# Vision layer with gamma-weighted attention, selective scan and routed expert feed-forward

A Trainium2 kernel in raw Bass, and a series of changes to it. Each change is traced through the code, then its result is given.

The kernel walks four images through a software pipeline of phases with 16 steps each. In one phase the head of the next image (folded attention products and projections), the state scan of the current image and the tail of earlier images (output projection, layer norms, routed feed-forward) run side by side. The tensor engine writes products into the PSUM tensors `work` and `tail`, and the scalar and vector engines read them out. Each use of these tensors has a running number: the pairs `work_full`/`work_read` and `tail_full`/`tail_read` count products and readings, so that a half of `work`, or the whole of `tail`, is overwritten only after it was read. The scan passes from `ub` and `decay` through the vector engine's `h` and Pool's `hc` to transposes that accumulate in `acc_y`, with further semaphores guarding the rotating slots.

## The inputs

The reference program's inputs, by name, type and shape:

~~~text
x: float32 [4, 1, 1024, 64]
L0_tok_d_gamma_batched: float32 [1024, 1024]
L0_tok_Wq: float32 [64, 64]
L0_tok_bq: float32 [64]
L0_tok_Wk: float32 [64, 64]
L0_tok_bk: float32 [64]
L0_tok_Wv: float32 [64, 64]
L0_tok_bv: float32 [64]
L0_tok_Wo: float32 [64, 64]
L0_tok_bo: float32 [64]
L0_tok_prelu_a: float32 []
L0_attn_W_in: float32 [64, 256]
L0_attn_b_in: float32 [256]
L0_attn_W_conv: float32 [128, 128]
L0_attn_b_conv: float32 [128]
L0_attn_A_log: float32 [128, 16]
L0_attn_W_bc: float32 [128, 32]
L0_attn_b_bc: float32 [32]
L0_attn_W_dt: float32 [128, 128]
L0_attn_b_dt: float32 [128]
L0_attn_W_out: float32 [128, 64]
L0_attn_b_out: float32 [64]
L0_ffn_route_id: int32 [64]
L0_ffn_Wi: float32 [128, 64]
L0_ffn_bi: float32 [128]
L0_ffn_Wr: float32 [2, 16, 128, 128]
L0_ffn_br: float32 [2, 16, 128]
L0_ffn_Ws: float32 [2, 1, 128, 128]
L0_ffn_bs: float32 [2, 1, 128]
L0_ffn_Wo: float32 [64, 128]
L0_ffn_bo: float32 [64]
~~~

## The kernel

This version passes the check below.

~~~python
from contextlib import ExitStack
import concourse.bass as bass
from concourse import mybir
F32 = mybir.dt.float32
BF16 = mybir.dt.bfloat16
I32 = mybir.dt.int32
ALU = mybir.AluOpType
ACT = mybir.ActivationFunctionType
AX = mybir.AxisListType
P = 128
IMAGES = 4
T = 1024
D = 64
INNER = 128
STATES = 16
HID = 128
EXPERTS = 16
LAYERS = 2
HALF = T // 2
TILES = T // P
GROUPS = 64
GROUPS_IMG = GROUPS // IMAGES
GROUP = T // GROUPS_IMG
STEPS = STATES
EPS = 1e-5
USE_Q, USE_S, USE_CONV, USE_GATE, USE_BC, USE_DT = 0, 2, 18, 20, 22, 24
WORK_USES = 26
SCORES = []
for _count in (0, 2, 2, 2, 2, 2, 2, 2, 2, 0, 0, 0, 0, 0, 0, 0):
    _first = sum(len(x) for x in SCORES)
    SCORES.append(range(_first, _first + _count))
USE_YT, USE_OUT1, USE_X1, USE_H1, USE_F0, USE_L1, USE_L2, USE_OUT2 = 0, 2, 3, 4, 5, 7, 9, 11
TAIL_USES = 12
TAIL_SETUP = 2
EARLY, LATE = 0, 1
TAIL_AT = {
    (2, LATE): USE_YT, (3, LATE): USE_YT + 1, (4, LATE): USE_OUT1, (5, LATE): USE_X1, (9, LATE): USE_H1,
    (11, LATE): USE_F0, (12, LATE): USE_F0 + 1, (13, LATE): USE_L1, (14, LATE): USE_L1 + 1,
    (15, LATE): USE_L2, (16, LATE): USE_L2 + 1, (17, LATE): USE_OUT2,
}
LN_AT = (6, 18)
LAST_STEPS = LN_AT[1] + 4
PACK = [
    ("wqb", P), ("wkb", P), ("wvb", P), ("wo_tok", D), ("w_main_t", 2 * D), ("w_conv", INNER), ("b_main", 1),
    ("b_conv", 1), ("bo_tok", 1), ("prelu_a", 1), ("a_log", STATES),
    ("ident", P), ("w_gate", 2 * INNER), ("b_gate", 1), ("w_bc", 4 * 2 * STATES), ("b_bc", 1),
    ("w_dt", INNER), ("b_dt", 1), ("w_out", D), ("b_out", 1), ("w_i", HID), ("b_i", 1),
    ("w_o", D), ("b_o", D), ("b_r", LAYERS * HID), ("b_s", LAYERS), ("w_s", LAYERS * HID), ("expert", 1),
]
PACK_AT = {}
PACK_COLS = 0
for _name, _cols in PACK:
    PACK_AT[_name] = (PACK_COLS, _cols)
    PACK_COLS += _cols
PACK_FIRST = PACK_AT["ident"][0]
def vit_layer(nc, xT, gammaT, packed, routed_w, route, out):
    with ExitStack() as ctx:
        def sb(name, shape, dt=F32):
            return ctx.enter_context(nc.sbuf_tensor(name, shape, dt))
        def ps(name, shape):
            return ctx.enter_context(nc.psum_tensor(name, shape, F32))
        def sem(name):
            return ctx.enter_context(nc.semaphore(name))
        pack = sb("pack", [P, PACK_COLS])
        gam = sb("gam", [P, TILES, T])
        expert_w = sb("expert_w", [P, LAYERS, EXPERTS + 1, HID])
        group_w = sb("group_w", [P, GROUPS_IMG, LAYERS, HID])
        sel = sb("sel", [P, STATES, P], BF16)
        wvo = sb("wvo", [P, D])
        wqk = sb("wqk", [P, P])
        w_mc = sb("w_mc", [P, 2, INNER])
        b_mc = sb("b_mc", [P, 1])
        neg_a = sb("neg_a", [P, STATES])
        route_i = sb("route_i", [EXPERTS, GROUPS], I32)
        route_f = sb("route_f", [EXPERTS, GROUPS])
        onehot = sb("onehot", [EXPERTS, GROUPS])
        route_ok = sb("route_ok", [1, 2, GROUPS])
        route_x = sb("route_x", [1, GROUPS], I32)
        group_b = sb("group_b", [P, LAYERS, GROUPS])
        ln_s = sb("ln_s", [P, 5, TILES])
        x_in = sb("x_in", [P, T])
        qT = sb("qT", [P, T])
        sp_pos = sb("sp_pos", [P, T])
        v_sb = sb("v_sb", [P, TILES, D])
        mixed = sb("mixed", [P, 2, T])
        pre = sb("pre", [P, 2, HALF])
        hT = sb("hT", [P, 2, HALF])
        bc = mixed[:, 0, :]
        xc = mixed[:, 1, :]
        gate = sb("gate", [P, 2, T])
        bc3 = sb("bc3", [P, 2, T], BF16)
        delta = sb("delta", [P, 2, T])
        u = sb("u", [P, 2, T])
        decay = sb("decay", [P, 2, T])
        ub = sb("ub", [P, 2, T])
        h = sb("h", [P, 3, T])
        c_row = sb("c_row", [P, 4, T])
        hc = sb("hc", [P, 2, T])
        y_t = sb("y_t", [P, T])
        h1T = y_t[:, 0:HALF]
        ln_x = sb("ln_x", [P, HALF])
        ln_q = sb("ln_q", [P, HALF])
        h1 = sb("h1", [P, HALF])
        h1b = sb("h1b", [P, HALF])
        f = sb("f", [P, T])
        yg = f
        res = ln_q
        acc_y = ps("acc_y", [P, T])
        b_row = ps("b_row", [P, T])
        work = ps("work", [P, T])
        acc_r = ps("acc_r", [P, HALF])
        tail = ps("tail", [P, HALF])
        c_dram = nc.dram_tensor("c_dram", (IMAGES, STATES, T), F32, kind="Internal").ap()
        def const(name, rows=P, row0=0):
            at, cols = PACK_AT[name]
            return pack[row0:row0 + rows, at:at + cols]
        ident = const("ident")
        w_bc4 = const("w_bc")
        s_pack = sem("first_constants_loaded")
        s_pack2 = sem("constants_loaded")
        s_gam = [sem(f"gamma_loaded_{j}") for j in range(TILES)]
        s_x = sem("x_loaded")
        s_route = sem("route_loaded")
        s_rw = sem("expert_weights_loaded")
        s_ones = sem("ones_row_set")
        s_sel0 = sem("selector_zeroed")
        s_sel = sem("selector_ready")
        s_wvo = sem("folded_weights_ready")
        s_mc0 = sem("conv_weights_zeroed")
        s_ea = sem("exp_a_ready")
        s_na = sem("neg_a_ready")
        s_rt = sem("route_steps")
        s_gb = sem("group_bias_ready")
        s_ws = sem("shared_weights_ready")
        s_cw = sem("combined_weights_ready")
        s_gw = [sem(f"group_weights_loaded_{g}") for g in range(2)]
        work_full = sem("work_full")
        work_read = sem("work_read")
        tail_full = sem("tail_full")
        tail_read = sem("tail_read")
        v_full = sem("v_full")
        v_ready = sem("v_ready")
        gv_done = sem("mixed_used")
        prelu_part = sem("prelu_parts")
        h_ready = sem("h_ready")
        bc_hi = sem("bc_high_ready")
        bc_rest = sem("bc_rest_ready")
        bc_mid = sem("bc_middle_ready")
        bc_rest2 = sem("bc_rest2_ready")
        bc_split = sem("bc_split_ready")
        c_stored = sem("c_stored")
        sp_step = sem("softplus_steps")
        sp_pos_ready = sem("softplus_positive_ready")
        delta_ready = sem("delta_ready")
        u_ready = sem("u_ready")
        b_ready = sem("b_row_ready")
        decay_ready = sem("decay_ready")
        ub_ready = sem("ub_ready")
        scan_done = sem("scan_done")
        c_loaded = [sem(f"c_row_loaded_{i}") for i in range(4)]
        hc_ready = sem("hc_ready")
        hc_used = sem("hc_used")
        y_read = sem("y_read")
        ln_sum = sem("ln_sum")
        ln_cent = sem("ln_centred")
        ln_sq = sem("ln_squared")
        ln_var = sem("ln_variance")
        ln_std = sem("ln_variance_eps")
        ln_log = sem("ln_log_steps")
        ln_pow = sem("ln_scale_ready")
        ln_out = sem("ln_out")
        h1b_ready = sem("h1_with_bias")
        stored = sem("out_stored")
        PHASES = range(-1, IMAGES + 2)
        def last_steps(p, n):
            return [(b, m) for b, m in ((p - 2, n + STEPS), (p - 1, n)) if 0 <= b < IMAGES and m < LAST_STEPS]
        def step_of(p, n):
            head = p + 1 if p + 1 < IMAGES else None
            scan = p if 0 <= p < IMAGES else None
            return head, scan, last_steps(p, n), STEPS * p + n
        def work_use(image, use):
            return WORK_USES * image + use
        def tail_use(image, use):
            return TAIL_SETUP + TAIL_USES * image + use
        def tail_to_read(n, half_step):
            return TAIL_AT.get((n, EARLY) if half_step == LATE else (n - 1, LATE))
        def bcast(ap, shape):
            return ap.unsqueeze(2).broadcast_to(shape)
        block = ctx.enter_context(nc.Block())
        @block.sync
        def _(sp):
            sp.dma_start(x_in[0:D, :], xT[0]).then_inc(s_x, 16)
            sp.dma_start(gam[:, 0, :], gammaT[0:P, :]).then_inc(s_gam[0], 16)
            for j in range(1, TILES):
                sp.dma_start(gam[:, j, :], gammaT[j * P:(j + 1) * P, :]).then_inc(s_gam[j], 16)
            sp.dma_start(expert_w[:, :, 0:EXPERTS, :], routed_w).then_inc(s_rw, 16)
            def load_c(k):
                b, n = k // STEPS, k % STEPS
                if n == 0:
                    sp.wait_ge(c_stored, 16 * (b + 1))
                if k >= 4:
                    sp.wait_ge(hc_ready, k - 3)
                sp.dma_start(c_row[:, k % 4, :], c_dram[b, n, :].partition_broadcast(P)).then_inc(c_loaded[k % 4], 16)
            def load_group(b, g):
                if b >= 1:
                    sp.wait_ge(tail_full, tail_use(b - 1, USE_L2 + g // 8) + 1)
                e = sp.value_load(route_x[0:1, GROUPS_IMG * b + g:GROUPS_IMG * b + g + 1],
                                  min_val=0, max_val=EXPERTS)
                sp.dma_start(group_w[:, g, :, :].unsqueeze(2), expert_w[:, :, bass.ds(e, 1), :])\
                    .then_inc(s_gw[g // 8], 16)
            for p in PHASES:
                for n in range(STEPS):
                    head, scan, last, k = step_of(p, n)
                    if head is not None and n == 11 and head + 1 < IMAGES:
                        sp.wait_ge(work_full, work_use(head, USE_CONV))
                        sp.dma_start(x_in[0:D, :], xT[head + 1]).then_inc(s_x, 16)
                    if head is not None and n == 14:
                        sp.wait_ge(work_read, work_use(head, USE_BC) + 2)
                        sp.dma_start(c_dram[head], mixed[STATES:2 * STATES, 0, :]).then_inc(c_stored, 16)
                    for ahead in {13: (), 14: (k + 2, k + 3)}.get(n, (k + 3,)):
                        if 0 <= ahead < STEPS * IMAGES:
                            load_c(ahead)
                    for b, m in last:
                        if m < 8:
                            if b == 0 and m == 0:
                                sp.wait_ge(s_rt, 5)
                                sp.wait_ge(s_cw, 3)
                            load_group(b, 2 * m)
                            load_group(b, 2 * m + 1)
                        if m == LN_AT[1] + 3:
                            sp.wait_ge(ln_out, 2 * b + 2)
                            for i in range(2):
                                sp.dma_start(out[b, i * HALF:(i + 1) * HALF, :].rearrange("(c t) d -> t c d", t=P),
                                             res[:, :].rearrange("p (c i d) -> p i c d", d=D, i=2)[:, i, :, :])\
                                    .then_inc(stored, 16)
            sp.wait_ge(stored, 32 * IMAGES)
        @block.tensor
        def _(pe):
            pe.wait_ge(s_pack, 16)
            nc.tensor.matmul(tail[:, 0:D], const("wvb", D), const("wo_tok", D), start=True, stop=True)
            nc.tensor.matmul(tail[:, D:D + P], const("wqb", D), const("wkb", D), start=True, stop=True)
            nc.tensor.matmul(tail[:, 192:192 + INNER], const("w_main_t"), const("w_conv"), start=True, stop=True)
            nc.tensor.matmul(tail[:, 320:321], const("w_conv"), const("b_main"), start=True, stop=True)\
                .then_inc(tail_full, 1)
            def begin_work(image, use):
                if work_use(image, use) >= 2:
                    pe.wait_ge(work_read, work_use(image, use) - 1)
            def begin_tail(image, use):
                pe.wait_ge(tail_read, tail_use(image, use))
            def project(image, use, weights, moving):
                for i in range(2):
                    begin_work(image, use + i)
                    nc.tensor.matmul(work[:, i * HALF:(i + 1) * HALF], weights, moving[:, i * HALF:(i + 1) * HALF],
                                     start=True, stop=True).then_inc(work_full, 1)
            def states_in(k):
                b, n = k // STEPS, k % STEPS
                if n == 0:
                    pe.wait_ge(bc_split, b + 1)
                    if b == 0:
                        pe.wait_ge(s_sel, 1)
                if k:
                    pe.wait_ge(ub_ready, k)
                for i in range(2):
                    mm = nc.tensor.matmul(b_row[:, i * HALF:(i + 1) * HALF], sel[:, n, :],
                                          bc3[:, b % 2, i * HALF:(i + 1) * HALF], start=True, stop=True)
                mm.then_inc(b_ready, 1)
            def states_out(k):
                b, n = k // STEPS, k % STEPS
                pe.wait_ge(hc_ready, k + 1)
                if n == 0 and b:
                    pe.wait_ge(y_read, b)
                for c in range(TILES):
                    mm = nc.tensor.matmul(acc_y[:, c * P:(c + 1) * P], hc[:, k % 2, c * P:(c + 1) * P], ident,
                                          start=(n == 0 and c % 4 == 0), stop=(n == STATES - 1), is_transpose=True,
                                          skip_group_check=True)
                mm.then_inc(hc_used, 1)
            def queries(b):
                pe.wait_ge(s_x, 16 * (b + 1))
                if b == 0:
                    pe.wait_ge(s_ones, 2)
                    pe.wait_ge(s_wvo, 5)
                project(b, USE_Q, wqk[:, :], x_in)
            def values(b):
                if b:
                    pe.wait_ge(prelu_part, 2 * b)
                for c in range(TILES):
                    mm = nc.tensor.matmul(acc_r[:, c * D:(c + 1) * D], x_in[:, c * P:(c + 1) * P],
                                          wvo[:, :], start=True, stop=True)
                mm.then_inc(v_full, 1)
            def head_part(b, n):
                for unit in SCORES[n - 1] if n else ():
                    j = unit // 2
                    if unit % 2 == 0:
                        continue
                    pe.wait_ge(work_read, work_use(b, USE_S + unit) + 1)
                    if j == 0:
                        pe.wait_ge(v_ready, b + 1)
                    for i in range(2):
                        mm = nc.tensor.matmul(acc_r[D * i:D * i + D, :], v_sb[:, j, :],
                                              mixed[:, j % 2, i * HALF:(i + 1) * HALF],
                                              start=(j == 0), stop=(j == TILES - 1), skip_group_check=True)
                    mm.then_inc(gv_done, 1)
            def scores(b, n):
                for unit in SCORES[n + 1] if n + 1 < STEPS else ():
                    j, i = unit // 2, unit % 2
                    begin_work(b, USE_S + unit)
                    if unit == 0:
                        pe.wait_ge(work_read, work_use(b, USE_S))
                    nc.tensor.matmul(work[:, i * HALF:(i + 1) * HALF], x_in[:, j * P:(j + 1) * P],
                                     qT[:, i * HALF:(i + 1) * HALF], start=True, stop=True).then_inc(work_full, 1)
                if n == 10:
                    gate_product(b)
                if n == 11:
                    pe.wait_ge(work_read, work_use(b, USE_CONV) + 2)
                    project(b, USE_BC, const("w_bc"), xc)
            def from_h(b, use, weights):
                for i in range(2):
                    begin_work(b, use + i)
                    nc.tensor.matmul(work[:, i * HALF:(i + 1) * HALF], weights(i), hT[:, b % 2, :],
                                     start=True, stop=True).then_inc(work_full, 1)
            def gate_product(b):
                if b == 0:
                    pe.wait_ge(s_pack2, 16)
                from_h(b, USE_GATE, lambda i: const("w_gate")[:, i * INNER:(i + 1) * INNER])
            def head_early(b, n):
                if n == 10:
                    pe.wait_ge(h_ready, b + 1)
                    from_h(b, USE_CONV, lambda i: w_mc[:, i, :])
                if n == 12:
                    project(b, USE_DT, const("w_dt"), xc)
            def last_part(b, n, half_step):
                use = TAIL_AT.get((n, half_step))
                if use is None:
                    return
                begin_tail(b, use)
                if use in (USE_YT, USE_YT + 1):
                    i = use - USE_YT
                    pe.wait_ge(y_read, b + 1)
                    for c in range(4 * i, 4 * i + 4):
                        mm = nc.tensor.transpose(tail[:, (c % 4) * P:(c % 4 + 1) * P], y_t[:, c * P:(c + 1) * P], ident)
                elif use == USE_OUT1:
                    pe.wait_ge(tail_read, tail_use(b, USE_YT) + 2)
                    for i in range(2):
                        mm = nc.tensor.matmul(tail[D * i:D * i + D, :], const("w_out"), yg[:, i * HALF:(i + 1) * HALF],
                                              start=True, stop=True, skip_group_check=True)
                elif use == USE_X1:
                    pe.wait_ge(tail_read, tail_use(b, USE_OUT1) + 1)
                    for c in range(TILES // 2):
                        mm = nc.tensor.transpose(tail[:, c * P:(c + 1) * P], yg[:, c * P:(c + 1) * P], ident)
                elif use == USE_H1:
                    pe.wait_ge(ln_out, 2 * b + 1)
                    for c in range(TILES // 2):
                        mm = nc.tensor.transpose(tail[:, c * P:(c + 1) * P], h1[:, c * P:(c + 1) * P], ident)
                elif use in (USE_F0, USE_F0 + 1):
                    i = use - USE_F0
                    mm = nc.tensor.matmul(tail[:, :], const("w_i", D, D * i), h1T[D * i:D * i + D, :],
                                          start=True, stop=True)
                elif use in (USE_L1, USE_L1 + 1, USE_L2, USE_L2 + 1):
                    layer, i = (use - USE_L1) // 2, (use - USE_L1) % 2
                    if layer == 0:
                        pe.wait_ge(s_gw[i], 16 * 8 * (b + 1))
                    for g in range(8 * i, 8 * i + 8):
                        mm = nc.tensor.matmul(tail[:, (g % 8) * GROUP:(g % 8 + 1) * GROUP], group_w[:, g, layer, :],
                                              f[:, g * GROUP:(g + 1) * GROUP], start=True, stop=True)
                elif use == USE_OUT2:
                    for c in range(TILES):
                        at = (2 * (c % 4) + c // 4) * D
                        mm = nc.tensor.matmul(tail[:, at:at + D], f[:, c * P:(c + 1) * P], const("w_o"),
                                              start=True, stop=True)
                mm.then_inc(tail_full, 1)
            queries(0)
            values(0)
            for p in PHASES:
                for n in range(STEPS):
                    head, scan, last, k = step_of(p, n)
                    if 0 <= k + 1 < STEPS * IMAGES:
                        states_in(k + 1)
                    for b, m in last:
                        last_part(b, m, EARLY)
                    if head is not None:
                        head_early(head, n)
                    if 0 <= k - 2 < STEPS * IMAGES:
                        states_out(k - 2)
                    if head is not None:
                        head_part(head, n)
                    for b, m in last:
                        last_part(b, m, LATE)
                    if head is not None:
                        scores(head, n)
                    if n == STEPS - 2 and p + 2 < IMAGES:
                        queries(p + 2)
                    if n == STEPS - 1 and p + 2 < IMAGES:
                        values(p + 2)
                    if p == -1 and n == 13:
                        pe.wait_ge(s_rt, 2)
                        pe.wait_ge(tail_read, 1)
                        for layer in range(LAYERS):
                            mm = nc.tensor.matmul(tail[:, layer * GROUPS:(layer + 1) * GROUPS],
                                                  const("b_r", EXPERTS)[:, layer * HID:(layer + 1) * HID],
                                                  onehot[:, :], start=True, stop=True)
                        mm.then_inc(tail_full, 1)
        @block.scalar
        def _(act):
            act.dma_start(pack[:, 0:PACK_FIRST], packed[:, 0:PACK_FIRST]).then_inc(s_pack, 16)
            act.dma_start(pack[:, PACK_FIRST:], packed[:, PACK_FIRST:]).then_inc(s_pack2, 16)
            act.preload_act_table_set("natural_log_exp_and_others")
            act.dma_start(route_i[:, :], route.partition_broadcast(EXPERTS)).then_inc(s_route, 16)
            act.wait_ge(s_pack, 16)
            nc.scalar.activation(neg_a[:, :], const("a_log"), ACT.Exp).then_inc(s_ea, 1)
            def decay_of(k):
                b, n = k // STEPS, k % STEPS
                if n == 0:
                    act.wait_ge(delta_ready, b + 1)
                    if b == 0:
                        act.wait_ge(s_na, 1)
                if k >= 2:
                    act.wait_ge(scan_done, k - 1)
                nc.scalar.activation(decay[:, k % 2, :], delta[:, b % 2, :], ACT.Exp, scale=neg_a[:, n:n + 1])\
                    .then_inc(decay_ready, 1)
            def halves(b, use, dst, func, **kw):
                for i in range(2):
                    act.wait_ge(work_full, work_use(b, use + i) + 1)
                    nc.scalar.activation(dst[:, i * HALF:(i + 1) * HALF], work[:, i * HALF:(i + 1) * HALF], func, **kw)\
                        .then_inc(work_read, 1)
            def gates(b):
                if b >= 2:
                    act.wait_ge(tail_read, tail_use(b - 2, USE_YT + 1) + 1)
                halves(b, USE_GATE, gate[:, b % 2, :], ACT.Silu, bias=const("b_gate"))
                act.preload_act_table_set("natural_log_exp_and_others")
            def queries(b):
                if b:
                    act.wait_ge(bc_split, b)
                halves(b, USE_Q, qT, ACT.Copy)
            def head_part(b, n):
                if n == 0:
                    act.wait_ge(v_full, b + 1)
                    nc.scalar.activation(v_sb[:, :, :], acc_r[:, :].rearrange("p (c d) -> p c d", d=D), ACT.Copy)\
                        .then_inc(v_ready, 1)
                if n == 10:
                    if b == 0:
                        act.wait_ge(s_wvo, 5)
                        act.wait_ge(s_pack2, 16)
                    halves(b, USE_CONV, xc, ACT.Silu, bias=b_mc[:, :])
                if n == 12:
                    act.wait_ge(work_read, work_use(b, USE_BC) + 2)
                    if b >= 2:
                        act.wait_ge(b_ready, STEPS * (b - 1))
                    nc.scalar.activation(bc3[:, b % 2, :], bc, ACT.Copy).then_inc(bc_hi, 1)
                if n == 13:
                    act.wait_ge(bc_rest, b + 1)
                    nc.scalar.activation(bc3[D:P, b % 2, :], qT[D:P, :], ACT.Copy).then_inc(bc_mid, 1)
                    if b >= 2:
                        act.wait_ge(decay_ready, STEPS * (b - 1))
                    for i in range(2):
                        act.wait_ge(sp_pos_ready, 2 * b + i + 1)
                        at = slice(i * HALF, (i + 1) * HALF)
                        nc.scalar.activation(delta[:, b % 2, at], work[:, at], ACT.Abs, bias=const("b_dt"))\
                            .then_inc(work_read, 1)
                    act.wait_ge(work_read, work_use(b, USE_DT) + 2)
                    nc.scalar.activation(delta[:, b % 2, :], delta[:, b % 2, :], ACT.Exp, scale=-1.0).then_inc(sp_step, 1)
            def last_part(b, n, half_step):
                if (n, half_step) == (1, LATE):
                    act.wait_ge(hc_used, STEPS * (b + 1))
                    nc.scalar.activation(y_t[:, :], acc_y[:, :], ACT.Copy).then_inc(y_read, 1)
                if half_step == LATE and n in LN_AT:
                    if n == LN_AT[0]:
                        act.wait_ge(tail_read, tail_use(b, USE_X1) + 1)
                    else:
                        act.wait_ge(ln_cent, b + 1)
                    if b:
                        act.wait_ge(stored, 32 * b)
                    nc.scalar.activation(ln_q[:, :], ln_x[:, :], ACT.Square).then_inc(ln_sq, 1)
                if half_step == EARLY and n - 2 in LN_AT:
                    count = 2 * b + LN_AT.index(n - 2)
                    act.wait_ge(ln_std, count + 1)
                    nc.scalar.activation(ln_s[:, 3, :], ln_s[:, 2, :], ACT.Ln).then_inc(ln_log, 1)
                    act.wait_ge(ln_log, 2 * count + 1)
                    nc.scalar.activation(ln_s[:, 3, :], ln_s[:, 3, :], ACT.Exp, scale=-0.5).then_inc(ln_log, 1)
                use = tail_to_read(n, half_step)
                if use == USE_H1:
                    act.wait_ge(tail_full, tail_use(b, use) + 1)
                    nc.scalar.activation(h1T, tail[:, :], ACT.Copy).then_inc(tail_read, 1)
                if use in (USE_F0, USE_F0 + 1):
                    i = use - USE_F0
                    act.wait_ge(tail_full, tail_use(b, use) + 1)
                    nc.scalar.activation(f[:, i * HALF:(i + 1) * HALF], tail[:, :], ACT.Relu, bias=const("b_i"))\
                        .then_inc(tail_read, 1)
                if use in (USE_L1, USE_L1 + 1, USE_L2, USE_L2 + 1):
                    layer, i = (use - USE_L1) // 2, (use - USE_L1) % 2
                    act.wait_ge(tail_full, tail_use(b, use) + 1)
                    for g in range(8 * i, 8 * i + 8):
                        op = nc.scalar.activation(f[:, g * GROUP:(g + 1) * GROUP],
                                                  tail[:, (g % 8) * GROUP:(g % 8 + 1) * GROUP], ACT.Relu,
                                                  bias=group_b[:, layer, GROUPS_IMG * b + g:GROUPS_IMG * b + g + 1])
                    op.then_inc(tail_read, 1)
            queries(0)
            for p in PHASES:
                for n in range(STEPS):
                    head, scan, last, k = step_of(p, n)
                    if head is not None and n == 11:
                        gates(head)
                    if 0 <= k + 1 < STEPS * IMAGES:
                        decay_of(k + 1)
                    if head is not None and n == 14:
                        b = head
                        act.wait_ge(sp_step, 2 * b + 1)
                        nc.scalar.activation(delta[:, b % 2, :], delta[:, b % 2, :], ACT.Ln, bias=1.0).then_inc(sp_step, 1)
                        act.wait_ge(bc_rest2, head + 1)
                        nc.scalar.activation(bc3[96:P, head % 2, :], qT[96:P, :], ACT.Copy).then_inc(bc_split, 1)
                    for b, m in last:
                        last_part(b, m, EARLY)
                    if head is not None:
                        head_part(head, n)
                    for b, m in last:
                        last_part(b, m, LATE)
                    if n == STEPS - 1 and p + 2 < IMAGES:
                        queries(p + 2)
        @block.gpsimd
        def _(pool):
            nc.gpsimd.memset(sel[:, :, :], 0.0).then_inc(s_sel0, 1)
            for i, lo in enumerate((0, 64, 96)):
                pool.wait_ge(s_sel0, i + 1)
                nc.gpsimd.affine_select(out=sel[:, :, :], in_=sel[:, :, :], compare_op=ALU.not_equal, fill=1.0,
                                        base=-lo, pattern=[[-1, STATES], [0, P]], channel_multiplier=1)\
                    .then_inc(s_sel if lo == 96 else s_sel0, 1)
            def combine_weights():
                pool.wait_ge(s_pack2, 16)
                for layer in range(LAYERS):
                    at = PACK_AT["w_s"][0] + layer * HID
                    nc.gpsimd.tensor_tensor(expert_w[:, layer, EXPERTS, :], pack[:, at:at + HID], ident, ALU.add)\
                        .then_inc(s_ws, 1)
                pool.wait_ge(s_ws, 2)
                pool.wait_ge(s_rw, 16)
                for layer in range(LAYERS):
                    w = expert_w[:, layer, 0:EXPERTS, :]
                    nc.gpsimd.tensor_tensor(w, w, expert_w[:, layer, EXPERTS, :].unsqueeze(1)
                                            .broadcast_to([P, EXPERTS, HID]), ALU.add).then_inc(s_cw, 1)
                pool.wait_ge(s_cw, 2)
                pool.sem_inc(s_cw, 1)
            def weigh(k):
                pool.wait_ge(scan_done, k + 1)
                pool.wait_ge(c_loaded[k % 4], 16 * (k // 4 + 1))
                if k >= 2:
                    pool.wait_ge(hc_used, k - 1)
                nc.gpsimd.tensor_tensor(hc[:, k % 2, :], h[:, k % 3, :], c_row[:, k % 4, :], ALU.mult)\
                    .then_inc(hc_ready, 1)
            def head_part(b, n):
                if n == 12:
                    pool.wait_ge(bc_hi, b + 1)
                    nc.gpsimd.tensor_tensor(qT[:, :], bc, bc3[:, b % 2, :], ALU.subtract).then_inc(bc_rest, 1)
                if n == 13:
                    pool.wait_ge(bc_mid, b + 1)
                    nc.gpsimd.tensor_tensor(qT[:, :], qT[:, :], bc3[:, b % 2, :], ALU.subtract).then_inc(bc_rest2, 1)
                if n == 14:
                    pool.wait_ge(sp_step, 2 * b + 2)
                    pool.wait_ge(sp_pos_ready, 2 * b + 2)
                    nc.gpsimd.tensor_tensor(delta[:, b % 2, :], delta[:, b % 2, :], sp_pos[:, :], ALU.add)\
                        .then_inc(delta_ready, 1)
            def last_part(b, n):
                if n == 10:
                    pool.wait_ge(ln_out, 2 * b + 1)
                    if b:
                        pool.wait_ge(tail_read, tail_use(b - 1, USE_OUT2) + 1)
                    nc.gpsimd.tensor_tensor(h1b[:, :].rearrange("p (c d) -> p c d", d=D),
                                            h1[:, :].rearrange("p (c d) -> p c d", d=D),
                                            const("b_o").unsqueeze(1).broadcast_to([P, TILES, D]), ALU.add)\
                        .then_inc(h1b_ready, 1)
            for p in PHASES:
                for n in range(STEPS):
                    head, scan, last, k = step_of(p, n)
                    if 0 <= k - 1 < STEPS * IMAGES:
                        weigh(k - 1)
                    if head is not None:
                        head_part(head, n)
                    for b, m in last:
                        last_part(b, m)
                    if p == -1 and n == 10:
                        combine_weights()
        @block.vector
        def _(dve):
            nc.vector.memset(x_in[D:P, :], 0.0).then_inc(s_ones, 1)
            nc.vector.memset(w_mc[:, :, :], 0.0).then_inc(s_mc0, 1)
            dve.wait_ge(s_ones, 1)
            nc.vector.memset(x_in[D:D + 1, :], 1.0).then_inc(s_ones, 1)
            dve.wait_ge(tail_full, 1)
            dve.wait_ge(s_pack, 16)
            nc.vector.tensor_copy(wqk[:, :], tail[:, D:D + P]).then_inc(s_wvo, 1)
            nc.vector.tensor_copy(wvo[:, :], tail[:, 0:D]).then_inc(s_wvo, 1)
            dve.wait_ge(s_mc0, 1)
            for i in range(2):
                nc.vector.tensor_copy(w_mc[D * i:D * i + D, i, :], tail[D * i:D * i + D, 192:192 + INNER])\
                    .then_inc(s_wvo, 1)
            nc.vector.tensor_tensor(b_mc[:, :], tail[:, 320:321], const("b_conv"), ALU.add).then_inc(s_wvo, 1)
            dve.wait_ge(s_wvo, 5)
            dve.sem_inc(tail_read, 1)
            dve.wait_ge(s_ea, 1)
            nc.vector.tensor_scalar(neg_a[:, :], neg_a[:, :], -1.0, None, ALU.mult).then_inc(s_na, 1)
            def routes():
                dve.wait_ge(s_route, 16)
                dve.wait_ge(s_pack2, 16)
                nc.vector.tensor_copy(route_f[:, :], route_i[:, :]).then_inc(s_rt, 1)
                dve.wait_ge(s_rt, 1)
                nc.vector.tensor_scalar(onehot[:, :], route_f[:, :], const("expert", EXPERTS), None, ALU.is_equal)\
                    .then_inc(s_rt, 1)
                nc.vector.tensor_scalar(route_ok[:, 0, :], route_f[0:1, :], 0.0, None, ALU.is_ge).then_inc(s_rt, 1)
                dve.wait_ge(s_rt, 3)
                nc.vector.scalar_tensor_tensor(out=route_ok[:, 1, :], in0=route_f[0:1, :], scalar=float(EXPERTS - 1),
                                               in1=route_ok[:, 0, :], op0=ALU.is_le, op1=ALU.mult).then_inc(s_rt, 1)
                dve.wait_ge(s_rt, 4)
                nc.vector.scalar_tensor_tensor(out=route_ok[:, 0, :], in0=route_f[0:1, :], scalar=float(EXPERTS),
                                               in1=route_ok[:, 1, :], op0=ALU.subtract, op1=ALU.mult)\
                    .then_inc(s_gb, 1)
                dve.wait_ge(s_gb, 1)
                nc.vector.tensor_scalar(route_x[:, :], route_ok[:, 0, :], float(EXPERTS), None, ALU.add)\
                    .then_inc(s_rt, 1)
            def group_bias():
                dve.wait_ge(tail_full, 2)
                for layer in range(LAYERS):
                    at = PACK_AT["b_s"][0] + layer
                    op = nc.vector.tensor_scalar(group_b[:, layer, :], tail[:, layer * GROUPS:(layer + 1) * GROUPS],
                                                 pack[:, at:at + 1], None, ALU.add)
                op.then_inc(tail_read, 1)
            def drive(k):
                b, n = k // STEPS, k % STEPS
                if n == 0:
                    dve.wait_ge(u_ready, b + 1)
                dve.wait_ge(b_ready, k + 1)
                if k >= 2:
                    dve.wait_ge(scan_done, k - 1)
                nc.vector.tensor_tensor(ub[:, k % 2, :], u[:, b % 2, :], b_row[:, :], ALU.mult).then_inc(ub_ready, 1)
            def scan_step(k):
                dve.wait_ge(ub_ready, k + 1)
                dve.wait_ge(decay_ready, k + 1)
                if k >= 3:
                    dve.wait_ge(hc_ready, k - 2)
                nc.vector.tensor_tensor_scan(h[:, k % 3, :], decay[:, k % 2, :], ub[:, k % 2, :], 0.0,
                                             ALU.mult, ALU.add).then_inc(scan_done, 1)
            def head_part(b, n):
                for unit in SCORES[n]:
                    j, i = unit // 2, unit % 2
                    at = slice(i * HALF, (i + 1) * HALF)
                    if b == 0:
                        dve.wait_ge(s_gam[j], 16)
                    dve.wait_ge(work_full, work_use(b, USE_S + unit) + 1)
                    if b and unit == 0:
                        dve.wait_ge(bc_rest, b)
                        dve.wait_ge(c_stored, 16 * b)
                    if b and unit == 2:
                        dve.wait_ge(u_ready, b)
                    if TILES * b + j >= 2 and i == 0:
                        dve.wait_ge(gv_done, TILES * b + j - 1)
                    nc.vector.tensor_tensor(mixed[:, j % 2, at], gam[:, j, at], work[:, at], ALU.mult)\
                        .then_inc(work_read, 1)
            def prelu(b):
                dve.wait_ge(gv_done, TILES * (b + 1))
                for i, op in enumerate((ALU.min, ALU.max)):
                    nc.vector.tensor_scalar(pre[:, i, :], acc_r[:, :], const("bo_tok"), 0.0, ALU.add, op)\
                        .then_inc(prelu_part, 1)
                dve.wait_ge(prelu_part, 2 * b + 2)
                if b >= 2:
                    dve.wait_ge(tail_read, tail_use(b - 2, USE_OUT1) + 1)
                nc.vector.scalar_tensor_tensor(out=hT[:, b % 2, :], in0=pre[:, 0, :], scalar=const("prelu_a"),
                                               in1=pre[:, 1, :], op0=ALU.mult, op1=ALU.add).then_inc(h_ready, 1)
            def states(b):
                for i in range(2):
                    dve.wait_ge(work_full, work_use(b, USE_BC + i) + 1)
                    dve.wait_ge(work_read, work_use(b, USE_BC + i))
                    at = slice(i * HALF, (i + 1) * HALF)
                    nc.vector.tensor_scalar(bc[:, at], work[:, at], const("b_bc"), None, ALU.add).then_inc(work_read, 1)
            def step_sizes(b):
                if b:
                    dve.wait_ge(delta_ready, b)
                for i in range(2):
                    dve.wait_ge(work_full, work_use(b, USE_DT + i) + 1)
                    at = slice(i * HALF, (i + 1) * HALF)
                    nc.vector.tensor_scalar(sp_pos[:, at], work[:, at], const("b_dt"), 0.0, ALU.add, ALU.max)\
                        .then_inc(sp_pos_ready, 1)
            def rows(ap):
                return ap.rearrange("p (c d) -> p c d", d=D)
            def norm(count, part, dst, src=None):
                x3 = rows(ln_x[:, :])
                if part == 0:
                    nc.vector.tensor_reduce(ln_s[:, 0, :], src, AX.X, ALU.add).then_inc(ln_sum, 1)
                    dve.wait_ge(ln_sum, count + 1)
                    nc.vector.scalar_tensor_tensor(out=x3, in0=bcast(ln_s[:, 0, :], [P, TILES, D]), scalar=-1.0 / D,
                                                   in1=src, op0=ALU.mult, op1=ALU.add)\
                        .then_inc(tail_read if count % 2 == 0 else ln_cent, 1)
                if part == 1:
                    dve.wait_ge(ln_sq, count + 1)
                    nc.vector.tensor_reduce(ln_s[:, 1, :], rows(ln_q[:, :]), AX.X, ALU.add).then_inc(ln_var, 1)
                    dve.wait_ge(ln_var, count + 1)
                    nc.vector.tensor_scalar(ln_s[:, 2, :], ln_s[:, 1, :], 1.0 / D, EPS, ALU.mult, ALU.add)\
                        .then_inc(ln_std, 1)
                if part == 2:
                    v, r, t = ln_s[:, 2, :], ln_s[:, 3, :], ln_s[:, 4, :]
                    dve.wait_ge(ln_log, 2 * count + 2)
                    nc.vector.tensor_tensor(t, r, r, ALU.mult).then_inc(ln_pow, 1)
                    dve.wait_ge(ln_pow, 3 * count + 1)
                    nc.vector.scalar_tensor_tensor(out=t, in0=t, scalar=-0.5, in1=v, op0=ALU.mult, op1=ALU.mult)\
                        .then_inc(ln_pow, 1)
                    dve.wait_ge(ln_pow, 3 * count + 2)
                    nc.vector.scalar_tensor_tensor(out=r, in0=t, scalar=1.5, in1=r, op0=ALU.add, op1=ALU.mult)\
                        .then_inc(ln_pow, 1)
                    dve.wait_ge(ln_pow, 3 * count + 3)
                    nc.vector.tensor_tensor(dst, x3, bcast(ln_s[:, 3, :], [P, TILES, D]), ALU.mult).then_inc(ln_out, 1)
            def last_part(b, n, half_step):
                use = tail_to_read(n, half_step)
                if use in (USE_YT, USE_YT + 1):
                    at = slice((use - USE_YT) * HALF, (use - USE_YT + 1) * HALF)
                    dve.wait_ge(tail_full, tail_use(b, use) + 1)
                    dve.wait_ge(work_read, work_use(b, USE_GATE) + 2)
                    nc.vector.tensor_tensor(yg[:, at], gate[:, b % 2, at], tail[:, :], ALU.mult).then_inc(tail_read, 1)
                if use == USE_OUT1:
                    dve.wait_ge(tail_full, tail_use(b, use) + 1)
                    nc.vector.scalar_tensor_tensor(out=yg[:, 0:HALF], in0=tail[:, :], scalar=const("b_out"),
                                                   in1=hT[:, b % 2, :], op0=ALU.add, op1=ALU.add).then_inc(tail_read, 1)
                if use == USE_X1:
                    dve.wait_ge(tail_full, tail_use(b, use) + 1)
                    norm(2 * b, 0, None, rows(tail[:, :]))
                if use == USE_OUT2:
                    dve.wait_ge(tail_full, tail_use(b, use) + 1)
                    dve.wait_ge(h1b_ready, b + 1)
                    nc.vector.tensor_tensor(ln_x[:, :], tail[:, :], h1b[:, :], ALU.add).then_inc(tail_read, 1)
                    dve.wait_ge(tail_read, tail_use(b, use) + 1)
                    norm(2 * b + 1, 0, None, rows(ln_x[:, :]))
                if (n, half_step) == (LN_AT[0] + 1, LATE):
                    norm(2 * b, 1, None)
                if (n, half_step) == (LN_AT[0] + 3, EARLY):
                    if b:
                        dve.wait_ge(h1b_ready, b)
                    norm(2 * b, 2, rows(h1[:, :]))
                if (n, half_step) == (LN_AT[1] + 1, LATE):
                    norm(2 * b + 1, 1, None)
                if (n, half_step) == (LN_AT[1] + 3, EARLY):
                    norm(2 * b + 1, 2, rows(res[:, :]))
            for p in PHASES:
                for n in range(STEPS):
                    head, scan, last, k = step_of(p, n)
                    if scan is not None:
                        drive(k)
                    if head is not None and n == 12:
                        states(head)
                    if head is not None and n == 13:
                        step_sizes(head)
                    for b, m in last:
                        last_part(b, m, EARLY)
                    if head is not None:
                        head_part(head, n)
                    if scan is not None:
                        scan_step(k)
                    for b, m in last:
                        last_part(b, m, LATE)
                    if head is not None and n == 9:
                        prelu(head)
                    if head is not None and n == 15:
                        dve.wait_ge(delta_ready, head + 1)
                        nc.vector.tensor_tensor(u[:, head % 2, :], delta[:, head % 2, :], xc, ALU.mult)\
                            .then_inc(u_ready, 1)
                    if p == -1 and n == 1:
                        routes()
                    if p == -1 and n == 13:
                        group_bias()
def kernel(**inputs):
    import numpy as np
    import concourse.bacc as bacc
    from concourse.bass_utils import run_bass_kernel_spmd
    a = {name: np.ascontiguousarray(value) for name, value in inputs.items()}
    tok = {n[len("L0_tok_"):]: v for n, v in a.items() if n.startswith("L0_tok_")}
    att = {n[len("L0_attn_"):]: v for n, v in a.items() if n.startswith("L0_attn_")}
    ffn = {n[len("L0_ffn_"):]: v for n, v in a.items() if n.startswith("L0_ffn_")}
    packed = np.zeros((P, PACK_COLS), np.float32)
    def place(name, value, row0=0, col0=0):
        at = PACK_AT[name][0] + col0
        packed[row0:row0 + value.shape[0], at:at + value.shape[1]] = value
    for name, w, b in (("wqb", tok["Wq"], tok["bq"]), ("wkb", tok["Wk"], tok["bk"]), ("wvb", tok["Wv"], tok["bv"])):
        place(name, w.T)
        place(name, b[:, None], 0, D)
    for i in range(2):
        place("w_main_t", att["W_in"][:, 0:INNER].T, 0, D * i)
        place("w_gate", att["W_in"][:, INNER:], D * i, INNER * i)
        place("bo_tok", tok["bo"][:, None], D * i)
    place("b_main", att["b_in"][0:INNER, None])
    place("b_gate", att["b_in"][INNER:, None])
    place("wo_tok", tok["Wo"])
    place("prelu_a", np.broadcast_to(tok["prelu_a"].reshape(1, 1), (P, 1)))
    place("ident", np.eye(P, dtype=np.float32))
    place("w_conv", att["W_conv"])
    place("b_conv", att["b_conv"][:, None])
    for i in range(4):
        place("w_bc", att["W_bc"], 0, 2 * STATES * i)
        place("b_bc", att["b_bc"][:, None], 2 * STATES * i)
    place("w_dt", att["W_dt"])
    place("b_dt", att["b_dt"][:, None])
    place("a_log", att["A_log"])
    place("w_out", att["W_out"])
    for i in range(2):
        place("b_out", att["b_out"][:, None], D * i)
        place("w_i", ffn["Wi"].T, D * i)
    place("b_i", ffn["bi"][:, None])
    place("w_o", ffn["Wo"].T)
    place("b_o", np.broadcast_to(ffn["bo"], (P, D)))
    for layer in range(LAYERS):
        place("b_r", ffn["br"][layer], 0, HID * layer)
        place("b_s", ffn["bs"][layer, 0][:, None], 0, layer)
        place("w_s", ffn["Ws"][layer, 0].T, 0, HID * layer)
    place("expert", np.arange(EXPERTS, dtype=np.float32)[:, None])
    arrays = {
        "xT": np.ascontiguousarray(a["x"].reshape(IMAGES, T, D).transpose(0, 2, 1)),
        "gammaT": np.ascontiguousarray(tok["d_gamma_batched"].T),
        "packed": packed,
        "routed_w": np.ascontiguousarray(ffn["Wr"].transpose(3, 0, 1, 2)),
        "route": ffn["route_id"],
    }
    nc = bacc.Bacc("TRN2", target_bir_lowering=False, num_devices=1)
    args = [nc.dram_tensor(name, v.shape, mybir.dt.from_np(v.dtype), kind="ExternalInput").ap()
            for name, v in arrays.items()]
    out = nc.dram_tensor("out", (IMAGES, T, D), F32, kind="ExternalOutput").ap()
    vit_layer(nc, *args, out)
    result = run_bass_kernel_spmd(nc, [arrays], core_ids=[0])
    return result.results[0]["out"]
~~~

## The check

Each version is built for the chip and then run in the instruction-level simulator with its race detector on. The run must end, and the outputs must be finite and agree with the reference within bounds. A version can fail by a data race (a PSUM bank conflict among them), a semaphore race, a deadlock, NaN or inf, wrong values, a read of memory that it has not written, or a refusal by the build. The simulator fills memory that was never written with NaN and refuses most reads of bytes that still belong to an earlier tile.

## Change 1, to the kernel above

~~~diff
--- before.py
+++ after.py
@@ -664,12 +664,13 @@
             def states(b):
                 for i in range(2):
                     dve.wait_ge(work_full, work_use(b, USE_BC + i) + 1)
-                    dve.wait_ge(work_read, work_use(b, USE_BC + i))
                     at = slice(i * HALF, (i + 1) * HALF)
                     nc.vector.tensor_scalar(bc[:, at], work[:, at], const("b_bc"), None, ALU.add).then_inc(work_read, 1)
             def step_sizes(b):
                 if b:
                     dve.wait_ge(delta_ready, b)
+                if b >= 2:
+                    dve.wait_ge(decay_ready, STEPS * (b - 1))
                 for i in range(2):
                     dve.wait_ge(work_full, work_use(b, USE_DT + i) + 1)
                     at = slice(i * HALF, (i + 1) * HALF)
~~~

The change drops the wait on `work_read` in `states` and adds to `step_sizes` a wait on `decay_ready` from the third image on. Two things are to be checked: whether the `work_read` count that admits the second `USE_BC` product into `work` still implies that `gates` has read that half, and whether the `decay_ready` count awaited in `step_sizes` is reached without needing later vector work.

For image 0, `USE_GATE` is uses 20 and 21 of `work`, and `USE_BC` is uses 22 and 23. Use 23 overwrites the half that held use 21, and `begin_work` makes the tensor engine wait for `work_read` >= 22 first. The two Silu reads in `gates` are meant to raise the count to 21 and 22. Use 22 needs only 21, so its product can be issued while the second Silu is outstanding. `states` then waits for `work_full` >= 23 alone, reads the first half and increments `work_read` as well.

That vector increment can be the one that makes the count 22. The wait before use 23 can pass on either engine's update, and the product may overwrite the half that the Silu still reads.

In `step_sizes` the new wait asks for `decay_ready` >= 16(b - 1). One step earlier the vector engine ran `scan_step(k)` with k = 16(b - 1) + 12, which awaited 16(b - 1) + 13. The new wait is already met and needs no later vector work. The break is the `work_read` count.

Verdict: it fails with a semaphore race.

Result: the version failed with a semaphore race.

~~~text
SemaphoreRace: DVE (I-3656) increments semaphore 127:work_read from 22 to 23 and is not ordered after PE (I-1383)'s wait for it >= 22, which can be met by Activation (I-2776) (incremented it to 22) and also by this update: on hardware the wait may pass after either.
~~~

## Change 2, to the kernel above

~~~diff
--- before.py
+++ after.py
@@ -308,26 +308,26 @@
                         pe.wait_ge(work_read, work_use(b, USE_S))
                     nc.tensor.matmul(work[:, i * HALF:(i + 1) * HALF], x_in[:, j * P:(j + 1) * P],
                                      qT[:, i * HALF:(i + 1) * HALF], start=True, stop=True).then_inc(work_full, 1)
-                if n == 10:
-                    gate_product(b)
+                if n in (11, 12):
+                    head_projections(b, n, LATE)
+            def head_projections(b, n, half_step):
                 if n == 11:
-                    pe.wait_ge(work_read, work_use(b, USE_CONV) + 2)
-                    project(b, USE_BC, const("w_bc"), xc)
-            def from_h(b, use, weights):
-                for i in range(2):
-                    begin_work(b, use + i)
-                    nc.tensor.matmul(work[:, i * HALF:(i + 1) * HALF], weights(i), hT[:, b % 2, :],
-                                     start=True, stop=True).then_inc(work_full, 1)
-            def gate_product(b):
-                if b == 0:
-                    pe.wait_ge(s_pack2, 16)
-                from_h(b, USE_GATE, lambda i: const("w_gate")[:, i * INNER:(i + 1) * INNER])
-            def head_early(b, n):
-                if n == 10:
-                    pe.wait_ge(h_ready, b + 1)
-                    from_h(b, USE_CONV, lambda i: w_mc[:, i, :])
+                    if half_step == EARLY:
+                        pe.wait_ge(h_ready, b + 1)
+                        if b == 0:
+                            pe.wait_ge(s_pack2, 16)
+                    use, weights = ((USE_CONV, w_mc[:, :, :].rearrange("p i c -> p (i c)")),
+                                    (USE_GATE, const("w_gate")))[half_step]
+                    for i in range(2):
+                        begin_work(b, use + i)
+                        nc.tensor.matmul(work[:, i * HALF:(i + 1) * HALF], weights[:, i * INNER:(i + 1) * INNER],
+                                         hT[:, b % 2, :], start=True, stop=True).then_inc(work_full, 1)
                 if n == 12:
-                    project(b, USE_DT, const("w_dt"), xc)
+                    if half_step == EARLY:
+                        pe.wait_ge(work_read, work_use(b, USE_CONV) + 2)
+                        project(b, USE_BC, const("w_bc"), xc)
+                    else:
+                        project(b, USE_DT, const("w_dt"), xc)
             def last_part(b, n, half_step):
                 use = TAIL_AT.get((n, half_step))
                 if use is None:
@@ -378,7 +378,7 @@
                     for b, m in last:
                         last_part(b, m, EARLY)
                     if head is not None:
-                        head_early(head, n)
+                        head_projections(head, n, EARLY)
                     if 0 <= k - 2 < STEPS * IMAGES:
                         states_out(k - 2)
                     if head is not None:
~~~

The change gathers the tensor engine's four head projections into `head_projections`, issuing `USE_CONV` and `USE_GATE` at step 11 and `USE_BC` and `USE_DT` at step 12. Two things are to be checked: whether the scalar engine's step-10 wait for `USE_CONV` closes no cycle with what the tensor engine awaits before issuing it, and whether each half of `work` is read before the next use overwrites it.

At step 10 the scalar engine issues `decay_of(k + 1)` and its `USE_H1` read before `head_part` waits for `USE_CONV`. Before that product, at step 11 of phase p, the tensor engine awaits `ub_ready` from `drive(16p + 11)`. This follows `scan_step(16p + 10)`, whose decay was issued at scalar step 9. It also awaits `h_ready`, signalled by `prelu` at vector step 9. None of these lies behind the scalar wait, so no cycle closes. The `USE_GATE` products need `work_read` 19 and 20 in image 0, which the step-10 Silu reads supply before `gates` waits at step 11. At step 12 `drive(16p + 12)`, which the tensor engine's `states_in` awaits before `USE_BC`, stands ahead of `states` in the vector loop.

The issue order stays 18 to 25, and odd uses fill the second half. Use u waits for u - 1 reads, so use u - 2, in the same half, has been read. `USE_BC` needs 21 and 22 from `gates`, and `USE_DT` needs 23 and 24 from `states`. `states` awaits `work_read` 22 before its first increment, so only `gates` can supply 22. The wait for `work_use(b, USE_CONV) + 2` has `xc` fully written before `USE_BC` reads it.

Verdict: it passes the check.

Result: the version passed the check.

## Change 3, to the kernel above

~~~diff
--- before.py
+++ after.py
@@ -436,7 +436,7 @@
                     act.wait_ge(v_full, b + 1)
                     nc.scalar.activation(v_sb[:, :, :], acc_r[:, :].rearrange("p (c d) -> p c d", d=D), ACT.Copy)\
                         .then_inc(v_ready, 1)
-                if n == 10:
+                if n == 11:
                     if b == 0:
                         act.wait_ge(s_wvo, 5)
                         act.wait_ge(s_pack2, 16)
@@ -458,6 +458,8 @@
                             .then_inc(work_read, 1)
                     act.wait_ge(work_read, work_use(b, USE_DT) + 2)
                     nc.scalar.activation(delta[:, b % 2, :], delta[:, b % 2, :], ACT.Exp, scale=-1.0).then_inc(sp_step, 1)
+                    act.wait_ge(sp_step, 2 * b + 1)
+                    nc.scalar.activation(delta[:, b % 2, :], delta[:, b % 2, :], ACT.Ln, bias=1.0).then_inc(sp_step, 1)
             def last_part(b, n, half_step):
                 if (n, half_step) == (1, LATE):
                     act.wait_ge(hc_used, STEPS * (b + 1))
~~~

The change moves the scalar engine's `USE_CONV` read from step 11's predecessor to step 11 and adds an `ACT.Ln` of `delta` after the `ACT.Exp` at step 13. Two things are to be checked: whether the `USE_GATE` products that `gates` awaits can be issued before that `USE_CONV` read, and whether `delta` receives one logarithm per image with `sp_step` counts matching their waits.

The scalar loop calls `gates(head)` at the top of step 11, ahead of `head_part`, where the `USE_CONV` read now stands. For image 0 `gates` waits for `work_full` >= 21, the first `USE_GATE` product. The tensor engine issues uses 18 and 19 at step 10, which brings `work_full` to 20. Then `gate_product` reaches `begin_work(0, USE_GATE)`, which waits for `work_read` >= 19.

The count is 18: two query reads and sixteen score reads. The nineteenth is the first Silu of `halves(b, USE_CONV, xc, ...)`, which stands behind `gates` in the scalar program. The scalar engine waits for product 21, the tensor engine for reading 19, and each owes the other its count. The circle is closed.

`delta` is also wrong. `ACT.Exp` and the new `ACT.Ln` at step 13 and the old `ACT.Ln` at step 14 make three `sp_step` increments per image against waits for `2 * b + 1` and `2 * b + 2`. The logarithm is applied twice, and Pool's wait for 2 can pass before the second. The scalar engine never leaves step 11 of image 0, so the deadlock is met first.

Verdict: it deadlocks.

Result: the version deadlocked.

~~~text
DeadlockException: Deadlock detected!
simulate(): machine quiescent with 18 timeline(s) still parked — deadlock:
  Core 0: ACT waits for PE, PE waits for ACT.
  Core 0: ACT is stuck at I-2768 (Activation, kernel.py:423): work_full (Sem126) is 20 and must be >= 21. PE I-1376 (Matmult, kernel.py:319) would add 1, but PE is stuck at it; 83 more instructions would add to it.
  Core 0: PE is stuck at I-1376 (Matmult, kernel.py:319): work_read (Sem127) is 18 and must be >= 19. ACT I-2768 (Activation, kernel.py:423) would add 1, but ACT is stuck at it; 85 more instructions would add to it.
  Core 0: SP is stuck at I-65 (DMACopy, kernel.py:219): work_read (Sem127) is 18 and must be >= 24. ACT I-2768 (Activati
~~~

## Change 4, on top of change 2

~~~diff
--- before.py
+++ after.py
@@ -485,8 +485,8 @@
                     act.wait_ge(tail_full, tail_use(b, use) + 1)
                     nc.scalar.activation(f[:, i * HALF:(i + 1) * HALF], tail[:, :], ACT.Relu, bias=const("b_i"))\
                         .then_inc(tail_read, 1)
-                if use in (USE_L1, USE_L1 + 1, USE_L2, USE_L2 + 1):
-                    layer, i = (use - USE_L1) // 2, (use - USE_L1) % 2
+                if use in (USE_L2, USE_L2 + 1):
+                    layer, i = 1, use - USE_L2
                     act.wait_ge(tail_full, tail_use(b, use) + 1)
                     for g in range(8 * i, 8 * i + 8):
                         op = nc.scalar.activation(f[:, g * GROUP:(g + 1) * GROUP],
@@ -551,11 +551,6 @@
                 if n == 13:
                     pool.wait_ge(bc_mid, b + 1)
                     nc.gpsimd.tensor_tensor(qT[:, :], qT[:, :], bc3[:, b % 2, :], ALU.subtract).then_inc(bc_rest2, 1)
-                if n == 14:
-                    pool.wait_ge(sp_step, 2 * b + 2)
-                    pool.wait_ge(sp_pos_ready, 2 * b + 2)
-                    nc.gpsimd.tensor_tensor(delta[:, b % 2, :], delta[:, b % 2, :], sp_pos[:, :], ALU.add)\
-                        .then_inc(delta_ready, 1)
             def last_part(b, n):
                 if n == 10:
                     pool.wait_ge(ln_out, 2 * b + 1)
@@ -717,6 +712,15 @@
                 if use == USE_X1:
                     dve.wait_ge(tail_full, tail_use(b, use) + 1)
                     norm(2 * b, 0, None, rows(tail[:, :]))
+                if use in (USE_L1, USE_L1 + 1):
+                    i = use - USE_L1
+                    dve.wait_ge(tail_full, tail_use(b, use) + 1)
+                    for g in range(8 * i, 8 * i + 8):
+                        at = GROUPS_IMG * b + g
+                        op = nc.vector.tensor_scalar(f[:, g * GROUP:(g + 1) * GROUP],
+                                                     tail[:, (g % 8) * GROUP:(g % 8 + 1) * GROUP],
+                                                     group_b[:, 0, at:at + 1], 0.0, ALU.add, ALU.max)
+                    op.then_inc(tail_read, 1)
                 if use == USE_OUT2:
                     dve.wait_ge(tail_full, tail_use(b, use) + 1)
                     dve.wait_ge(h1b_ready, b + 1)
@@ -742,6 +746,10 @@
                         states(head)
                     if head is not None and n == 13:
                         step_sizes(head)
+                    if head is not None and n == 15:
+                        dve.wait_ge(sp_step, 2 * head + 2)
+                        nc.vector.tensor_tensor(delta[:, head % 2, :], delta[:, head % 2, :], sp_pos[:, :], ALU.add)\
+                            .then_inc(delta_ready, 1)
                     for b, m in last:
                         last_part(b, m, EARLY)
                     if head is not None:
~~~

The change moves the `USE_L1` bias and Relu from the scalar to the vector engine, and the addition of `sp_pos` to `delta` from Pool to the vector engine at step 15. Two things are to be checked: whether `tail_full` and `tail_read` still order all accesses to `f`, `tail` and `group_b` across the engines, and whether the `sp_step` wait alone covers the addition's reads of `delta` and `sp_pos`.

`begin_tail` admits use t only at `tail_read` >= t, and its reader waits for `tail_full` >= t + 1. The eight vector operations therefore overwrite a half of `f` after the `USE_L1` products that read it. The last one increments `tail_read`; the Trainium skill's PSUM page calls the vector queue strict FIFO. The `USE_L2` products wait for that count, and the scalar engine rewrites `f` after them. `group_bias` wrote `group_b` and raised `tail_read` to 2, which is `TAIL_SETUP`, so every image's reads on both engines follow it. The vector wait at step 14 is for a product of step 13 that needs the scalar read of `USE_F0 + 1` and group weights, not later vector work. The wait for `USE_L1 + 1` at step 15 is for a product of step 14, which needs vector work through step 14 alone.

`ACT.Abs` waits for `sp_pos_ready` at 2b + 1 and 2b + 2, `ACT.Exp` waits for both through `work_read`, and `ACT.Ln` waits for `sp_step` 2b + 1 and raises it to 2b + 2. The single wait thus covers both `sp_pos` halves and the last write of `delta`. That `ACT.Ln` needs scans only through vector step 13, so the wait at step 15 can be met.

Verdict: it passes the check.

Result: the version passed the check.
